# A change to a kernel

A Trainium2 kernel in raw Bass. Each change is traced through the code before it is run; then its result is given, and at the end why.

## The inputs

From the reference program:

~~~python
kernel_name = 'mk_flamingo_gated_d2_seqx_r8_0cca89'
~~~

The reference program's inputs, by name, type and shape:

~~~text
x: float32 [2, 512, 128]
ctx_1024: float32 [2, 32, 128]
mask_Bx1xSxS2_bk1: bool [2, 1, 512, 32]
g_xattn: float32 [2]
g_ffn: float32 [2]
L0_xattn_Wq: float32 [128, 128]
L0_xattn_bq: float32 [128]
L0_xattn_Wk: float32 [128, 128]
L0_xattn_bk: float32 [128]
L0_xattn_Wv: float32 [128, 128]
L0_xattn_bv: float32 [128]
L0_xattn_Wo: float32 [128, 128]
L0_xattn_bo: float32 [128]
L0_ffn_gamma1: float32 [128]
L0_ffn_Wq: float32 [128, 128]
L0_ffn_bq: float32 [128]
L0_ffn_Wdown: float32 [128, 64]
L0_ffn_bdown: float32 [64]
L0_ffn_Wup: float32 [64, 256]
L0_ffn_bup: float32 [256]
L0_ffn_Wo: float32 [128, 128]
L0_ffn_bo: float32 [128]
L0_ffn_gamma2: float32 [128]
L0_ffn_Wg: float32 [128, 8]
L0_ffn_bg: float32 [8]
L0_ffn_We: float32 [8, 128, 128]
L1_xattn_Wq: float32 [128, 128]
L1_xattn_bq: float32 [128]
L1_xattn_Wk: float32 [128, 128]
L1_xattn_bk: float32 [128]
L1_xattn_Wv: float32 [128, 128]
L1_xattn_bv: float32 [128]
L1_xattn_Wo: float32 [128, 128]
L1_xattn_bo: float32 [128]
L1_ffn_Wr: float32 [128, 64]
L1_ffn_br: float32 [64]
L1_ffn_Wup: float32 [64, 128, 32]
L1_ffn_bup: float32 [64, 32]
L1_ffn_Wgate: float32 [64, 128, 32]
L1_ffn_bgate: float32 [64, 32]
L1_ffn_Wdown: float32 [64, 32, 128]
L1_ffn_bdown: float32 [64, 128]
~~~

## The kernel

This version passes the check below. Parts that the changes do not touch are left out, as marked.

~~~python
from contextlib import ExitStack
import concourse.bass as bass
from concourse import mybir
ALU = mybir.AluOpType
ACT = mybir.ActivationFunctionType
AX = mybir.AxisListType
F32 = mybir.dt.float32
F32R = mybir.dt.float32r
U8 = mybir.dt.uint8
def at_least(eng, sem, value):
    if value > 0:
        eng.wait_ge(sem, value)
class Steps:
    def __init__(self, eng, sem):
        self.eng, self.sem, self.n = eng, sem, 0
    def mark(self, ins):
        ins.then_inc(self.sem, 1)
        self.n += 1
        return self.n
    def wait(self, n=None):
        self.eng.wait_ge(self.sem, self.n if n is None else n)
def gated_layers(nc, a, out):
    B, S, D = a["x"].shape
    C = a["ctx_1024"].shape[1]
    HD = 8
    H = D // HD
    T = B * S
    P = 128
    NT = T // P
    TB = S // P
    L = a["L0_ffn_Wdown"].shape[1]
    E0 = a["L0_ffn_We"].shape[0]
    E1, _, EH = a["L1_ffn_Wup"].shape
    G = 64
    NG = T // G
    BUDGET = NG * 16
    NC = E1 * EH // P
    EC = P // EH
    CH = P // C
    HC = H // CH
    HC9 = HD + 1
    SC = float(HD) ** -0.5
    HALF = T // 2
    GH = HALF // G
    assert P == D and B == 2 and HALF == S == 512 and 2 * E1 == P and H * C == 512
    with ExitStack() as ctx:
        def sb(name, shape, dt=F32):
            return ctx.enter_context(nc.sbuf_tensor(name, shape, dt))
        def bank(name):
            return ctx.enter_context(nc.psum_tensor(name, [P, 512], F32))
        def sem(name):
            return ctx.enter_context(nc.semaphore(name))
# ... lines 53 to 87 left out
        sel = sb("sel", [P, 2, NC, P], F32R)
# ... lines 89 to 92 left out
        def shared(*dims):
            n = 1
            for d in dims:
                n *= d
            part = early[:, taken[0]:taken[0] + n]
            taken[0] += n
            assert taken[0] <= NC * T
            names = "abc"[:len(dims)]
            return part.rearrange(f"p ({' '.join(names)}) -> p {' '.join(names)}", **dict(zip(names, dims)))
# ... lines 102 to 112 left out
        mv = sb("mv", [P, 4 * NT, 2])
        lnv = sb("lnv", [P, 4 * NT])
        rstd = sb("rstd", [P, 4 * NT])
# ... lines 116 to 148 left out
        rmx = sb("rmx", [P, NT])
        rex = sb("rex", [P, 2, E1])
        rsum = sb("rsum", [P, NT])
        rrec = sb("rrec", [P, NT])
        rsc = sb("rsc", [P, TB, 2, E1])
        rT = sb("rT", [P, HALF])
        sort = [sb(f"sort{i}", [P, HALF]) for i in (0, 1)]
# ... lines 156 to 167 left out
        silu = sb("silu", [P, 4, HALF])
        sel_f32 = silu[:, :, :].rearrange("p a t -> p (a t)")
        gsb = sb("gsb", [P, 3, HALF])
        fsr = sb("fsr", [P, 2, HALF], F32R)
# ... lines 172 to 180 left out
        BC = (pS0, pS1, pTA, pTB)
# ... lines 182 to 196 left out
        consts = sem("consts")
        sel_done = sem("sel_done")
        pool_steps = sem("pool_steps")
        vec_steps = sem("vec_steps")
# ... lines 201 to 207 left out
        part_ps = sem("part_ps")
        part_read = sem("part_read")
        wkv_done = sem("wkv_done")
        vblk_done = sem("vblk_done")
# ... lines 212 to 214 left out
        stats = sem("stats")
        rstd_done = sem("rstd_done")
        y_done = sem("y_done")
        yT_ps = sem("yT_ps")
        yT_done = sem("yT_done")
        q_ps = sem("q_ps")
# ... lines 221 to 225 left out
        eT_done = sem("eT_done")
        o_ps = sem("o_ps")
        o_done = sem("o_done")
        oT_ps = sem("oT_ps")
        oT_done = sem("oT_done")
        w_ps = sem("w_ps")
        w_read = sem("w_read")
        qkv_done = sem("qkv_done")
        mulqk = sem("mulqk")
        redqk = sem("redqk")
        sB_done = sem("sB_done")
        eB_done = sem("eB_done")
        sumB = sem("sumB")
        mulav = sem("mulav")
        mulav_vec = sem("mulav_vec")
        yB_ready = sem("yB_ready")
        yB_done = sem("yB_done")
        xp_done = sem("xp_done")
        hgate_done = sem("hgate_done")
        hgT_ps = sem("hgT_ps")
        hgT_done = sem("hgT_done")
        redav = sem("redav")
        h2_done = sem("h2_done")
        h2T_ps = sem("h2T_ps")
        h2T_done = sem("h2T_done")
        gl_ps = sem("gl_ps")
        gmx_done = sem("gmx_done")
        gex_done = sem("gex_done")
        moe_ps = sem("moe_ps")
        moe_read = sem("moe_read")
        rmx_done = sem("rmx_done")
# ... lines 257 to 260 left out
        up_ps = sem("up_ps")
        gate_ps = sem("gate_ps")
        silu_done = sem("silu_done")
        gsb_done = sem("gsb_done")
        hg_pool = sem("hg_pool")
        hg_dve = sem("hg_dve")
        pick_vec = sem("pick_vec")
        pick_ps = sem("pick_ps")
        allgs_done = sem("allgs_done")
        fs_done = sem("fs_done")
        bc_ps = sem("bc_ps")
        h_done = sem("h_done")
        down_ps = sem("down_ps")
        fT_done = sem("fT_done")
        res_ps = sem("res_ps")
        res_done = sem("res_done")
        BO0, BOF, BO1, BV0, BV1, BQKV = (i * D for i in range(6))
        BG = BQKV + 3 * D
        BR = BG + E0
        SCHEDULE = []
        for stage, lead, last in (("A", 4, NT + 1), ("B", 4, NT + 2), ("C", 4, NT + 1), ("D", 3, NT)):
            new = [(stage, i) for i in range(-lead, last + 1)]
            if SCHEDULE:
                old, SCHEDULE = SCHEDULE[-lead:], SCHEDULE[:-lead]
                new = [step for pair in zip(old, new[:lead]) for step in pair] + new[lead:]
            SCHEDULE += new
        PARTS = 6
        HP = 11
        UNITS = [(c, b) for c in range(NC) for b in range(2)]
        def on_dve(u):
            return u % 4 == 3
        def dve_units(u):
            return u // 4
        def pool_units(u):
            return u - u // 4
        SORT = []
        k = 2
        while k <= HALF:
            SORT.append((k, None))
            j = k // 4
# ... lines 301 to 304 left out
        MERGE = [(HALF, HALF // 2), (HALF, HALF // 4), (HALF, HALF // 8)]
# ... lines 306 to 308 left out
        def _(sp):
            def col(name):
                return a[name].rearrange("(n a) -> n a", a=1)
            def row(name):
                return a[name].rearrange("(a n) -> a n", a=1)
            def attention_weight(l, i):
                sp.dma_start(w_in[l][:, i, :], a[f"L{l}_xattn_" + ("Wq", "Wk", "Wv", "Wo")[i]]).then_inc(
                    ld_w[l][int(i != 1)], 16)
# ... lines 317 to 340 left out
            for i, w in enumerate(("bup", "bgate")):
                sp.dma_start(bug_in[i * NC:(i + 1) * NC, :],
                             a["L1_ffn_" + w].rearrange("(c j) h -> c (j h)", j=EC)).then_inc(ld_bug, 16)
            for name, at, n in (("L0_ffn_bq", BQKV, D), ("L0_ffn_bo", BOF, D), ("L0_ffn_bg", BG, E0),
                                ("L1_xattn_bo", BO1, D), ("L1_ffn_br", BR, E1)):
                sp.dma_start(brow[0:1, at:at + n], row(name)).then_inc(ld_rows[2], 16)
            mr = a["mask_Bx1xSxS2_bk1"].rearrange("b o (t p) c -> p (b o t) c", p=P)
# ... lines 348 to 350 left out
            sp.dma_start(wgate[:, :, :], a["L1_ffn_Wgate"].rearrange("e d h -> d e h")).then_inc(ld_up, 16)
            sp.dma_start(wdn[:, :, :], a["L1_ffn_Wdown"].rearrange("(c j) h d -> (j h) c d", j=EC)).then_inc(ld_up, 16)
            sp.wait_ge(bdn_zero, 2)
            for b in range(2):
                sp.dma_start(bdn[b * E1:(b + 1) * E1, b, :], a["L1_ffn_bdown"]).then_inc(ld_up, 16)
            orr = out.rearrange("b (t p) d -> p (b t) d", p=P)
            for b in range(2):
                sp.wait_ge(res_done, TB * (b + 1))
                sp.dma_start(orr[:, b * TB:(b + 1) * TB, :], res[:, b * TB:(b + 1) * TB, :]).then_inc(stored, 16)
            sp.wait_ge(stored, 32)
        @block.gpsimd
        def _(pool):
            steps = Steps(pool, pool_steps)
            def mask_from(tile, value, *selects):
                steps.mark(nc.gpsimd.memset(tile, value))
                for op, fill, base, pattern, mult in selects:
                    steps.wait()
                    steps.mark(nc.gpsimd.affine_select(out=tile, in_=tile, compare_op=op, fill=fill, base=base,
                                                       pattern=pattern, channel_multiplier=mult))
            mask_from(ident[:, :], 0.0, (ALU.not_equal, 1.0, 0, [[-1, P]], 1))
            steps.wait()
            nc.gpsimd.memset(neg[:, :], -1e9).then_inc(consts, 1)
            mask_from(row0[:, :], 0.0, (ALU.not_equal, 1.0, 0, [[0, P]], 1))
            mask_from(jmask[:, :], 1.0, (ALU.is_ge, 0.0, 0, [[-C, CH]], 1),
                      (ALU.is_ge, 0.0, C - 1, [[C, CH]], -1))
            mask_from(headmask[:, :], 1.0, (ALU.is_ge, 0.0, 0, [[-HD, H]], 1),
                      (ALU.is_ge, 0.0, HD - 1, [[HD, H]], -1))
            steps.wait()
            nc.gpsimd.memset(ones[:, :], 1.0).then_inc(consts, 1)
            def block_keys(l):
                pool.wait_ge(kT_done[l], 1)
                for b in range(B):
                    nc.gpsimd.tensor_tensor(
                        kblk[l][:, b, :, :],
                        kT[l][:, b * C:(b + 1) * C].unsqueeze(1).to_broadcast([P, H, C]),
                        headmask[:, :].unsqueeze(2).to_broadcast([P, H, C]), ALU.mult).then_inc(kblk_done, 1)
            block_keys(0)
            pool.wait_ge(ld_ffn0, 16 * 10)
            nc.gpsimd.tensor_scalar(wqkv[:, 0:D], fq_in[:, :], gam[:, 0:1], None, ALU.mult).then_inc(scaled0, 1)
            nc.gpsimd.tensor_scalar(wg[:, :], wg[:, :], gam[:, 1:2], None, ALU.mult).then_inc(scaled0, 1)
            we2 = we[:, :, :].rearrange("p e f -> p (e f)")
            pool.wait_ge(tg_done, 1)
            nc.gpsimd.tensor_scalar(we2, we2, gam[:, 1:2], tg[:, 2:3], ALU.mult, ALU.mult).then_inc(scaled0, 1)
            mask_from(swap[:, :], 0.0, (ALU.not_equal, 1.0, E1, [[-1, P]], 1), (ALU.not_equal, 1.0, -E1, [[-1, P]], 1))
            mask_from(samehalf[:, :].rearrange("p (b e) -> p b e", b=2), 1.0,
                      (ALU.is_ge, 0.0, 0, [[-E1, 2], [0, E1]], 1), (ALU.is_ge, 0.0, E1 - 1, [[E1, 2], [0, E1]], -1))
            mask_from(low2high[:, :].rearrange("p (b e) -> p b e", b=2), 1.0,
                      (ALU.is_ge, 0.0, E1 - 1, [[0, 2], [0, E1]], -1), (ALU.is_ge, 0.0, -1, [[1, 2], [0, E1]], 0))
            mask_from(upto[:, :], 1.0, (ALU.is_ge, 0.0, 0, [[1, P]], -1))
            steps.wait()
            steps.mark(nc.gpsimd.tensor_tensor(upto[:, :], upto[:, :], samehalf[:, :], ALU.mult))
            mask_from(high[:, :], 1.0, (ALU.is_ge, 0.0, -E1, [[0, 1]], 1))
            mask_from(halfcol[:, :], 1.0, (ALU.is_ge, 0.0, 0, [[-E1, 2]], 1), (ALU.is_ge, 0.0, E1 - 1, [[E1, 2]], -1))
            for b in range(2):
                mask_from(sel_f32.rearrange("p (c j h) -> p c j h", c=NC, j=EC), 0.0,
                          (ALU.not_equal, 1.0, -b * E1, [[-EC, NC], [-1, EC], [0, EH]], 1))
                steps.wait()
                nc.gpsimd.tensor_copy(sel[:, b, :, :].rearrange("p c q -> p (c q)"), sel_f32).then_inc(sel_done, 1)
                pool.wait_ge(sel_done, b + 1)
            block_keys(1)
            def mul_qk(t):
                pool.wait_ge(qkv_done, t + 1)
                at_least(pool, redqk, t - 1)
                q = qkv[:, t % 4, 0:D].rearrange("p (h d) -> p h d", h=H)
                k = qkv[:, t % 4, D:2 * D].rearrange("p (h d) -> p h d", h=H)
                nc.gpsimd.tensor_tensor(prod[:, t % 2, :].rearrange("p (h g d) -> p h g d", h=H, g=H),
                                        q.unsqueeze(2).to_broadcast([P, H, H, HD]),
                                        k.unsqueeze(1).to_broadcast([P, H, H, HD]), ALU.mult).then_inc(mulqk, 1)
            def mul_av(t):
                pool.wait_ge(eB_done, t + 1)
                at_least(pool, redav, t - 1)
                w = eB[:, t % 2, :].rearrange("p (h g) -> p h g", h=H)
                v = qkv[:, t % 4, 2 * D:3 * D].rearrange("p (d g) -> p d g", d=HD)
                nc.gpsimd.tensor_tensor(prov[:, t % 2, :].rearrange("p (h d g) -> p h d g", h=H, d=HD)[:, 0:HP],
                                        w[:, 0:HP].unsqueeze(2).to_broadcast([P, HP, HD, H]),
                                        v.unsqueeze(1).to_broadcast([P, HP, HD, H]), ALU.mult).then_inc(mulav, 1)
            for t in range(NT + 1):
                if t < NT:
                    mul_qk(t)
                if t >= 1:
                    mul_av(t - 1)
            for u, (c, b) in enumerate(UNITS):
                if not on_dve(u):
                    m = pool_units(u)
                    pool.wait_ge(gsb_done, m + 1)
                    if u < 4:
                        pool.wait_ge(rT_ps, 1)
                    nc.gpsimd.tensor_tensor(hg[:, c, b * HALF:(b + 1) * HALF], gsb[:, m % 3, :], silu[:, u % 4, :],
                                            ALU.mult).then_inc(hg_pool, 1)
        @block.scalar
        def _(act):
            steps = Steps(act, act_steps)
            def col(name):
                return a[name].rearrange("(n a) -> n a", a=1)
            for i, g in enumerate(("g_xattn", "g_ffn")):
                act.dma_start(gcol[:, 2 * i:2 * i + 2], a[g].partition_broadcast(P)).then_inc(ld_gate, 16)
            act.dma_start(bcol[:, 1:2], col("L0_xattn_bk")).then_inc(ld_b[0], 16)
# ... lines 448 to 455 left out
            def setup0():
                act.wait_ge(setup_ps, 3)
                nc.scalar.activation(wT[0][:, 0, :], pE[0][:, 0:D], ACT.Copy).then_inc(wT_done, 1)
                nc.scalar.activation(wT[0][:, 2:4, :].rearrange("p i n -> p (i n)"), pE[0][:, D:3 * D],
                                     ACT.Copy).then_inc(wT_done, 1)
                act.wait_ge(ld_b[0], 32)
                steps.mark(nc.scalar.mul(bqs[:, 0:1], bcol[:, 0:1], SC))
                steps.wait()
            def weights_ready(k):
                if k in (0, 1, 2, 4):
                    act.wait_ge(part_ps, k + 1)
                if k == 0:
                    nc.scalar.activation(wT[1][:, 0:3, :].rearrange("p i n -> p (i n)"), pTB[:, P:P + 3 * D],
                                         ACT.Copy).then_inc(part_read, 1)
                elif k == 1:
                    steps.mark(nc.scalar.activation(wT[1][:, 3, :], pTB[:, P:2 * P], ACT.Copy))
                    nc.scalar.activation(bug[:, :, :].rearrange("p i c -> p (i c)"), pTB[:, 2 * P:2 * P + 2 * NC],
                                         ACT.Copy).then_inc(part_read, 1)
                    act.wait_ge(ld_b[1], 32)
                    steps.mark(nc.scalar.mul(bqs[:, 1:2], bcol[:, 2:3], SC))
                elif k == 2:
                    nc.scalar.activation(kT[1][:, :], pTB[:, P:P + B * C], ACT.Identity, bias=bcol[:, 3:4]).then_inc(kT_done[1], 1)
                    nc.scalar.activation(wdT[:, :], pTB[0:L, 2 * P:2 * P + D], ACT.Copy).then_inc(part_read, 1)
                elif k == 4:
                    kv = pTB[:, P:P + 2 * D].rearrange("p (g k d) -> p k g d", g=H, k=2)
                    nc.scalar.activation(wqkv[:, D:2 * D].rearrange("p (g d) -> p g d", g=H), kv[:, 0], ACT.Copy,
                                         scale=gam[:, 0:1]).then_inc(wkv_done, 1)
                    nc.scalar.activation(wqkv[:, 2 * D:3 * D].rearrange("p (d g) -> p g d", g=H), kv[:, 1], ACT.Copy,
                                         scale=gam[:, 0:1]).then_inc(part_read, 1)
            std_step = {}
            def rstd_of(n):
                act.wait_ge(stats, n + 1)
                k = steps.mark(nc.scalar.activation(lnv[:, n:n + 1], mv[:, n, 1:2], ACT.Ln, bias=eps[:, 0:1]))
                if NT <= n < 2 * NT:
                    t = n - NT
                    k2 = steps.mark(nc.scalar.activation(lnu[:, t:t + 1], mv[:, n, 1:2], ACT.Ln,
                                                         bias=eps[:, 1:2], scale=1.0 + 1e-6))
                    steps.wait(k)
                    steps.mark(nc.scalar.activation(rstd[:, n:n + 1], lnv[:, n:n + 1], ACT.Exp, scale=-0.5))
                    steps.wait(k2)
                    std_step[t] = steps.n
                    nc.scalar.activation(ustd[:, t:t + 1], lnu[:, t:t + 1], ACT.Exp, scale=-0.5).then_inc(rstd_done, 1)
                else:
                    steps.wait(k)
                    nc.scalar.activation(rstd[:, n:n + 1], lnv[:, n:n + 1], ACT.Exp, scale=-0.5).then_inc(rstd_done, 1)
            def copy_yT(n):
                act.wait_ge(yT_ps, n + 1)
                if n < 3 * NT:
                    m = n - 2
                    if m >= 0:
                        if NT <= m < 2 * NT:
                            act.wait_ge(proj_ps, m + 1)
                        else:
                            act.wait_ge(q_ps, (m if m < NT else m - NT) + 1)
                    dst = yT[:, n % 2, :]
                else:
                    dst = yTD[:, (n - 3 * NT) * P:(n - 3 * NT + 1) * P]
                nc.scalar.activation(dst, pTA[:, 0:P], ACT.Copy).then_inc(yT_done, 1)
            def copy_oT(n):
                act.wait_ge(oT_ps, n + 1)
                at_least(act, w_ps, n - 1)
                nc.scalar.activation(oT[:, n % 2, :], pTB[:, 0:P], ACT.Copy).then_inc(oT_done, 1)
            def attention(l, i):
                base, k0 = 2 * l * NT, l * NT
                t = i
                if 0 <= t < NT:
                    k = k0 + t
                    act.wait_ge(e_shift, k + 1)
                    nc.scalar.activation(e[:, k % 2, :], e[:, k % 2, :], ACT.Exp).then_inc(e_done, 1)
                if l == 0 and 2 <= i <= PARTS + 1:
                    weights_ready(i - 2)
                t = i + 2
                if 0 <= t < NT:
                    n, k = base + t, k0 + t
                    act.wait_ge(q_ps, k + 1)
                    at_least(act, proj_ps, n - 1)
                    nc.scalar.activation(qT[:, k % 2, :], pTA[:, 256:256 + P], ACT.Identity,
                                         bias=bqs[:, l:l + 1], scale=SC).then_inc(q_done, 1)
                t = i
                if 0 <= t < NT:
                    k = k0 + t
                    act.wait_ge(eT_ps, k + 1)
                    at_least(act, o_ps, k - 1)
                    nc.scalar.activation(eT[:, k % 2, :], pE[k % 2][:, :], ACT.Copy).then_inc(eT_done, 1)
                if 0 <= i + 3 < NT:
                    copy_yT(base + i + 3)
                if 0 <= i - 1 < NT:
                    copy_oT(base + i - 1)
                if 0 <= i - 2 < NT:
                    rstd_of(base + NT + i - 2)
            def normalise(t):
                act.wait_ge(rstd_done, NT + t + 1)
                k = steps.mark(nc.scalar.activation(nmu[:, t:t + 1], ustd[:, t:t + 1], ACT.Copy, scale=negm[:, t:t + 1]))
                steps.wait(std_step[t])
                steps.mark(nc.scalar.activation(nmr[:, t:t + 1], rstd[:, NT + t:NT + t + 1], ACT.Copy, scale=negm[:, t:t + 1]))
                steps.wait(k)
                at_least(act, yT_ps, NT + t - 1)
                nc.scalar.activation(y[:, t % 2, :], x[:, t, :], ACT.Identity, bias=nmu[:, t:t + 1],
                                     scale=ustd[:, t:t + 1]).then_inc(yB_ready, 1)
                steps.wait(k + 1)
                nc.scalar.activation(yB[:, t, :], x[:, t, :], ACT.Identity, bias=nmr[:, t:t + 1],
                                     scale=rstd[:, NT + t:NT + t + 1]).then_inc(yB_done, 1)
            def heads(i):
                t = i - 2
                if 0 <= t < NT:
                    act.wait_ge(xp_done, t + 1)
                    steps.mark(nc.scalar.activation(sq[:, :], xp[:, t % 2, :], ACT.Square, accum_out=ssq[:, t:t + 1]))
                    steps.wait()
                    steps.mark(nc.scalar.activation(lns[:, t:t + 1], ssq[:, t:t + 1], ACT.Ln, bias=eps[:, 2:3], scale=1.0 / D))
                    steps.wait()
                    steps.mark(nc.scalar.activation(rms[:, t:t + 1], lns[:, t:t + 1], ACT.Exp, scale=-0.5))
                    steps.wait()
                    at_least(act, h2T_ps, t - 1)
                    nc.scalar.activation(h2[:, t % 2, :], xp[:, t % 2, :], ACT.Copy, scale=rms[:, t:t + 1]).then_inc(h2_done, 1)
                t = i + 2
                if 0 <= t < NT:
                    copy_yT(NT + t)
                t = i - 2
                if 0 <= t < NT:
                    act.wait_ge(h2T_ps, t + 1)
                    at_least(act, gl_ps, t)
                    nc.scalar.activation(h2T[:, :], pO[:, 0:P], ACT.Copy).then_inc(h2T_done, 1)
                t = i + 2
                if 0 <= t < NT:
                    act.wait_ge(proj_ps, NT + t + 1)
                    at_least(act, mulav, t - 3)
                    at_least(act, mulav_vec, t - 3)
                    nc.scalar.activation(qkv[:, t % 4, :], pS[t % 2][:, 0:3 * D], ACT.Copy).then_inc(qkv_done, 1)
                if 0 <= i < NT:
                    act.wait_ge(sB_done, i + 1)
                    at_least(act, mulav, i - 1)
                    at_least(act, mulav_vec, i - 1)
                    at_least(act, sumB, i - 1)
                    nc.scalar.activation(eB[:, i % 2, :], sB[:, i % 2, :], ACT.Exp, scale=SC).then_inc(eB_done, 1)
                t = i - 2
                if 0 <= t < NT:
                    act.wait_ge(gmx_done, t + 1)
                    nc.scalar.activation(gex[:, t % 2, :], pW[:, 256:256 + E0], ACT.Exp, bias=gmx[:, t:t + 1],
                                         accum_out=gsum[:, t:t + 1]).then_inc(gex_done, 1)
                if 0 <= i - 1 < NT:
                    copy_oT(NT + i - 1)
                if 0 <= t < NT:
                    act.wait_ge(gex_done, t + 1)
                    at_least(act, hgT_ps, 2 * t)
                    for k in range(E0):
                        ins = nc.scalar.activation(hgate[:, k, :], h2[:, t % 2, :], ACT.Copy, scale=gex[:, t % 2, k:k + 1])
                        if k % (E0 // 2) == E0 // 2 - 1:
                            ins.then_inc(hgate_done, 1)
                if 0 <= i + 4 < NT:
                    normalise(i + 4)
                if 0 <= t < NT:
                    for j in range(2):
                        act.wait_ge(hgT_ps, 2 * t + j + 1)
                        at_least(act, moe_ps, t)
                        nc.scalar.activation(hgateT[:, j * 512:(j + 1) * 512], pE[j][:, :], ACT.Copy).then_inc(hgT_done, 1)
                if 0 <= i - 3 < NT:
                    rstd_of(2 * NT + i - 3)
            def router(i):
                if 0 <= i + 2 < NT:
                    copy_yT(3 * NT + i + 2)
                if 0 <= i < NT:
                    act.wait_ge(rmx_done, i + 1)
                    at_least(act, rsc_done, i - 1)
                    nc.scalar.activation(rex[:, i % 2, :], pS[i % 2][:, 0:E1], ACT.Exp, bias=rmx[:, i:i + 1],
                                         accum_out=rsum[:, i:i + 1]).then_inc(rex_done, 1)
            for stage, i in SCHEDULE:
                if (stage, i) == ("A", -4):
                    act.wait_ge(eps_set, 3)
                    for n in range(TB):
                        rstd_of(n)
                    setup0()
                if (stage, i) == ("A", -1):
                    for n in range(TB, NT):
                        rstd_of(n)
                {"A": lambda i: attention(0, i), "B": heads, "C": lambda i: attention(1, i), "D": router}[stage](i)
            act.wait_ge(rT_ps, 1)
            nc.scalar.activation(rT[:, :], pTB[:, :], ACT.Copy).then_inc(rT_done, 1)
            for u, (c, b) in enumerate(UNITS):
                act.wait_ge(up_ps, u + 1)
                if u >= 4:
                    act.wait_ge(*((hg_dve, dve_units(u - 4) + 1) if on_dve(u) else (hg_pool, pool_units(u - 4) + 1)))
                nc.scalar.activation(silu[:, u % 4, :], pS[b][:, :], ACT.Silu, bias=bug[:, 0, c:c + 1]).then_inc(silu_done, 1)
                if not on_dve(u):
                    m = pool_units(u)
                    act.wait_ge(gate_ps, u + 1)
                    at_least(act, hg_pool, m - 2)
                    nc.scalar.activation(gsb[:, m % 3, :], pE[b][:, :], ACT.Identity, bias=bug[:, 1, c:c + 1]).then_inc(gsb_done, 1)
            act.wait_ge(pick_ps, 1)
            for b in range(2):
                nc.scalar.activation(allgs[:, b * HALF:(b + 1) * HALF], (pTA, pTB)[b][:, :], ACT.Copy).then_inc(allgs_done, 1)
            for b in range(2):
                act.wait_ge(down_ps, b + 1)
                nc.scalar.activation(fT[:, b * HALF:(b + 1) * HALF], pE[b][:, :], ACT.Copy).then_inc(fT_done, 1)
        @block.tensor
        def _(pe):
            mm = nc.tensor.matmul
            transpose = nc.tensor.transpose
            def bias(dst, row):
                return mm(dst, row0[:, :], row, start=False, stop=True)
            def values(l, b, dst):
                mm(dst, ctx4[:, b, :, :].rearrange("p j k -> p (j k)"), wT[l][:, 2, :], start=True, stop=False)
                at = (BV0, BV1)[l]
                return bias(dst, brow[:, at:at + D])
# ... lines 659 to 674 left out
            values(0, 1, pS1[:, 0:D]).then_inc(setup_ps, 1)
            def weights_ready(k):
                if k == 0:
                    pe.wait_ge(ld_w[1][0], 16)
                    pe.wait_ge(ld_w[1][1], 48)
                    for i in range(3):
                        m = transpose(pTB[:, P + i * D:P + (i + 1) * D], w_in[1][:, i, :], ident[:, :])
                elif k == 1:
                    pe.wait_ge(ld_bug, 32)
                    transpose(pTB[:, P:2 * P], w_in[1][:, 3, :], ident[:, :])
                    m = transpose(pTB[:, 2 * P:2 * P + 2 * NC], bug_in[:, :], ident[0:2 * NC, 0:2 * NC])
                elif k == 2:
                    pe.wait_ge(ld_ffn0, 16 * 10)
                    mm(pTB[:, P:P + B * C], wT[1][:, 1, :], ctxT[:, :])
                    m = transpose(pTB[0:L, 2 * P:2 * P + D], fdown_in[:, :], ident[:, :])
                elif k == 3:
                    pe.wait_ge(ld_rows[1], 16)
                    values(1, 0, pTB[:, P:P + D])
                    m = values(1, 1, pTB[:, P + D:P + 2 * D])
                elif k == 4:
                    m = mm(pTB[:, P:P + 2 * D], wdT[:, :], fup_in[:, :])
                elif k == 5:
                    m = mm(pTB[0:1, P:P + 2 * D], bdown_col[:, :], fup_in[:, :])
                m.then_inc(part_ps, 1)
            def queries_before(n):
                return min(n, NT) + min(max(n - 2 * NT, 0), NT)
            def transpose_y(n):
                if NT <= n < 2 * NT:
                    pe.wait_ge(yB_ready, n - NT + 1)
                else:
                    pe.wait_ge(y_done, (n if n < NT else n - NT) + 1)
                if n == 0:
                    pe.wait_ge(kT_done[0], 1)
                at_least(pe, yT_done, n)
                at_least(pe, q_done, queries_before(n))
                transpose(pTA[:, 0:P], y[:, n % 2, :], ident[:, :]).then_inc(yT_ps, 1)
            def transpose_o(n):
                pe.wait_ge(o_done, n + 1)
                at_least(pe, oT_done, n)
                at_least(pe, part_read, min(n, PARTS))
                transpose(pTB[:, 0:P], o[:, n % 2, :], ident[:, :]).then_inc(oT_ps, 1)
            def project_o(n, w, bo):
                pe.wait_ge(oT_done, n + 1)
                at_least(pe, w_read, n)
                if NT < n < 2 * NT:
                    pe.wait_ge(gex_done, n - NT)
                elif n >= 2 * NT:
                    pe.wait_ge(gex_done, NT)
                mm(pW[:, 0:D], oT[:, n % 2, :], w, start=True, stop=False)
                bias(pW[:, 0:D], bo).then_inc(w_ps, 1)
            def scores_bank_free(n):
                if n < 2:
                    pe.wait_ge(vblk_done, 2)
                    return
                st, t = divmod(n - 2, NT)
                pe.wait_ge(*((e_shift, t + 1), (qkv_done, t + 1), (e_shift, NT + t + 1), (rex_done, t + 1))[st])
            def attention(l, i):
                base, k0 = 2 * l * NT, l * NT
                t = i
                if 0 <= t < NT:
                    k = k0 + t
                    pe.wait_ge(e_done, k + 1)
                    at_least(pe, eT_done, k - 1)
                    if l == 1 and t < 2:
                        pe.wait_ge(hgT_done, 2 * NT)
                    for c in range(HC):
                        m = transpose(pE[k % 2][:, c * P:(c + 1) * P], e[:, k % 2, c * P:(c + 1) * P], ident[:, :])
                    m.then_inc(eT_ps, 1)
                if 0 <= i + 3 < NT:
                    transpose_y(base + i + 3)
                if 0 <= i - 1 < NT:
                    transpose_o(base + i - 1)
                t = i + 2
                if 0 <= t < NT:
                    n, k, b = base + t, k0 + t, t // TB
                    pe.wait_ge(q_done, k + 1)
                    scores_bank_free(n)
                    pe.wait_ge(kblk_done, 2 * l + b + 1)
                    mm(pS[n % 2][:, :], qT[:, k % 2, :],
                       kblk[l][:, b, :, :].rearrange("p h k -> p (h k)")).then_inc(proj_ps, 1)
                t = i
                if 0 <= t < NT:
                    n, k, b = base + t, k0 + t, t // TB
                    pe.wait_ge(eT_done, k + 1)
                    if l == 0:
                        at_least(pe, o_done, n)
                    elif t > 0:
                        pe.wait_ge(o_done, n)
                    else:
                        pe.wait_ge(moe_read, NT)
                        pe.wait_ge(h2T_done, NT)
                        pe.wait_ge(vblk_done, 4)
                    w9 = CH * HC9
                    for c in range(HC):
                        m = mm(pO[:, c * w9:(c + 1) * w9], eT[:, k % 2, c * P:(c + 1) * P],
                               vblk[l][:, b, c, :, :].rearrange("p j d -> p (j d)"))
                    m.then_inc(o_ps, 1)
                t = i + 3
                if 0 <= t < NT:
                    pe.wait_ge(yT_done, base + t + 1)
                    mm(pTA[:, 256:256 + P], wT[l][:, 0, :], yT[:, (base + t) % 2, :]).then_inc(q_ps, 1)
                if 0 <= i - 1 < NT:
                    at = (BO0, BO1)[l]
                    project_o(base + i - 1, wT[l][:, 3, :], brow[:, at:at + D])
                if l == 0 and 1 <= i <= PARTS:
                    weights_ready(i - 1)
            def heads(i):
                t = i - 2
                if 0 <= t < NT:
                    pe.wait_ge(h2_done, t + 1)
                    at_least(pe, h2T_done, t)
                    at_least(pe, moe_read, t - 1)
                    if t == 0:
                        pe.wait_ge(o_done, NT)
                    transpose(pO[:, 0:P], h2[:, t % 2, :], ident[:, :]).then_inc(h2T_ps, 1)
                t = i + 2
                if 0 <= t < NT:
                    transpose_y(NT + t)
                t = i - 2
                if 0 <= t < NT:
                    pe.wait_ge(h2T_done, t + 1)
                    at_least(pe, w_read, NT + t)
                    mm(pW[:, 256:256 + E0], h2T[:, :], wg[:, :], start=True, stop=False)
                    bias(pW[:, 256:256 + E0], brow[:, BG:BG + E0]).then_inc(gl_ps, 1)
                t = i + 2
                if 0 <= t < NT:
                    n = NT + t
                    pe.wait_ge(yT_done, n + 1)
                    scores_bank_free(n)
                    mm(pS[n % 2][:, 0:3 * D], yT[:, n % 2, :], wqkv[:, :], start=True, stop=False)
                    bias(pS[n % 2][:, 0:3 * D], brow[:, BQKV:BQKV + 3 * D]).then_inc(proj_ps, 1)
                if 0 <= i - 1 < NT:
                    transpose_o(NT + i - 1)
                    project_o(NT + i - 1, fo[:, :], brow[:, BOF:BOF + D])
                t = i - 2
                if 0 <= t < NT:
                    for j in range(2):
                        pe.wait_ge(hgate_done, 2 * t + j + 1)
                        at_least(pe, hgT_done, 2 * t)
                        if t == 0:
                            pe.wait_ge(eT_done, NT)
                        for k in range(E0 // 2):
                            m = transpose(pE[j][:, k * P:(k + 1) * P], hgate[:, j * E0 // 2 + k, :], ident[:, :])
                        m.then_inc(hgT_ps, 1)
                    at_least(pe, moe_read, t)
                    for k in range(E0):
                        if k % (E0 // 2) == 0:
                            pe.wait_ge(hgT_done, 2 * t + 1 + k // (E0 // 2))
                        m = mm(pO[:, P:2 * P], hgateT[:, k * P:(k + 1) * P], we[:, k, :], start=k == 0, stop=k == E0 - 1)
                    m.then_inc(moe_ps, 1)
            def router(i):
                t = i + 2
                if 0 <= t < NT:
                    n = 3 * NT + t
                    transpose_y(n)
                    pe.wait_ge(yT_done, n + 1)
                    scores_bank_free(n)
                    mm(pS[n % 2][:, 0:E1], yTD[:, t * P:(t + 1) * P], wr[:, :], start=True, stop=False)
                    bias(pS[n % 2][:, 0:E1], brow[:, BR:BR + E1]).then_inc(proj_ps, 1)
            for stage, i in SCHEDULE:
                if (stage, i) == ("B", -2):
                    pe.wait_ge(wkv_done, 1)
                    pe.wait_ge(part_read, PARTS)
                    pe.wait_ge(scaled0, 3)
                    pe.wait_ge(ld_rows[2], 16 * 5)
                    pe.wait_ge(ld_ffn1, 16)
                {"A": lambda i: attention(0, i), "B": heads, "C": lambda i: attention(1, i), "D": router}[stage](i)
            def transpose_scores():
                pe.wait_ge(rsc_done, NT)
                for j in range(TB):
                    m = transpose(pTB[:, j * P:(j + 1) * P], rsc[:, j, :, :].rearrange("p b e -> p (b e)"), ident[:, :])
                m.then_inc(rT_ps, 1)
# ... lines 847 to 849 left out
            for u, (c, b) in enumerate(UNITS):
                cols = yTD[:, b * HALF:(b + 1) * HALF]
                at_least(pe, silu_done, u - 1)
                mm(pS[b][:, :], wup[:, c * EC:(c + 1) * EC, :].rearrange("p j h -> p (j h)"), cols).then_inc(up_ps, 1)
                if u == 0:
                    transpose_scores()
                if u >= 2:
                    pe.wait_ge(*((hg_dve, dve_units(u - 2) + 1) if on_dve(u - 2) else (gsb_done, pool_units(u - 2) + 1)))
                mm(pE[b][:, :], wgate[:, c * EC:(c + 1) * EC, :].rearrange("p j h -> p (j h)"), cols).then_inc(gate_ps, 1)
            pe.wait_ge(pick_vec, 1)
            pe.wait_ge(rT_done, 1)
# ... lines 861 to 878 left out
            pe.wait_ge(hg_pool, pool_units(len(UNITS)))
            pe.wait_ge(sel_done, 2)
            pe.wait_ge(allgs_done, 2)
            pe.wait_ge(fs_done, 2)
            def spread(u):
                c, b = UNITS[u]
                at_least(pe, h_done, u - 3)
                for part in range(2):
                    m = mm(BC[u % 4][:, :], sel[:, b, c, :], fsr[:, part, :], start=part == 0, stop=part == 1)
                m.then_inc(bc_ps, 1)
            for u in range(2):
# ... lines 890 to 893 left out
            for u, (c, b) in enumerate(UNITS):
# ... lines 895 to 897 left out
                mm(pE[b][:, :], wdn[:, c, :], hg[:, c, b * HALF:(b + 1) * HALF], start=c == 0, stop=False)
                if c == NC - 1:
                    mm(pE[b][:, :], bdn[:, b, :], fs[:, :], start=False, stop=True).then_inc(down_ps, 1)
            pe.wait_ge(h_done, len(UNITS))
# ... lines 902 to 908 left out
        def _(dve):
# ... lines 910 to 912 left out
            for k, val in enumerate((1e-5, 1e-11, 1e-6)):
                v.memset(eps[:, k:k + 1], val).then_inc(eps_set, 1)
            v.memset(bdn[E1:P, 0, :], 0.0).then_inc(bdn_zero, 1)
            v.memset(bdn[0:E1, 1, :], 0.0).then_inc(bdn_zero, 1)
            def masked_values(l, b, src):
                vv = src.rearrange("p (c j d) -> p c j d", c=HC, j=CH)
                v.tensor_copy(vblk[l][:, b, :, :, HD], jmask[:, :].unsqueeze(1).to_broadcast([P, HC, CH]))
                v.tensor_tensor(vblk[l][:, b, :, :, 0:HD], vv,
                                jmask[:, :].unsqueeze(1).unsqueeze(3).to_broadcast([P, HC, CH, HD]),
                                ALU.mult).then_inc(vblk_done, 1)
            def setup0():
                dve.wait_ge(setup_ps, 1)
                v.tensor_copy(ctxT[:, :], pO[:, 0:B * C]).then_inc(ctx_done, 1)
                v.tensor_copy(ctx4[:, :, :, :], pO[:, 0:B * C].rearrange("p (b k) -> p b k", b=B).unsqueeze(2)
                              .to_broadcast([P, B, CH, C])).then_inc(ctx_done, 1)
                dve.wait_ge(setup_ps, 2)
                v.tensor_copy(wT[0][:, 1, :], pE[1][:, 0:D]).then_inc(wk_done, 1)
            def weights_ready(k):
                if k in (3, 5):
                    dve.wait_ge(part_ps, k + 1)
                if k == 3:
                    for b in range(B):
                        masked_values(1, b, pTB[:, P + b * D:P + (b + 1) * D])
                    dve.wait_ge(vblk_done, 4)
                    v.memset(scale3[:, 0, 0:1], 0.0).then_inc(part_read, 1)
                elif k == 5:
                    dve.wait_ge(ld_ffn0, 16 * 10)
                    kvp = pTB[0:1, P:P + 2 * D].rearrange("p (g k d) -> p k g d", g=H, k=2)
                    kvb = bup_row[:, :].rearrange("p (g k d) -> p k g d", g=H, k=2)
                    steps.mark(v.tensor_tensor(brow[0:1, BQKV + D:BQKV + 2 * D].rearrange("p (g d) -> p g d", g=H),
                                               kvp[:, 0], kvb[:, 0], ALU.add))
                    steps.wait()
                    v.tensor_tensor(brow[0:1, BQKV + 2 * D:BQKV + 3 * D].rearrange("p (d g) -> p g d", g=H),
                                    kvp[:, 1], kvb[:, 1], ALU.add).then_inc(part_read, 1)
            def statistics(*tiles):
                for n in tiles:
                    at_least(dve, stats, n - TB + 1)
                    steps.mark(v.bn_stats(st6[:, n % TB, :], x[:, n % NT, :]))
                first = steps.n - len(tiles) + 1
                for k, n in enumerate(tiles):
                    steps.wait(first + k)
                    if NT <= n < 2 * NT:
                        steps.mark(v.bn_aggr(mv[:, n, :], st6[:, n % TB, :]))
                        steps.wait()
                        v.tensor_scalar(negm[:, n - NT:n - NT + 1], mv[:, n, 0:1], -1.0, None, ALU.mult).then_inc(stats, 1)
                    else:
                        v.bn_aggr(mv[:, n, :], st6[:, n % TB, :]).then_inc(stats, 1)
            def normalise(n):
                t = n % NT
                dve.wait_ge(rstd_done, n + 1)
                at_least(dve, yT_ps, n - 1)
                v.tensor_scalar(y[:, n % 2, :], x[:, t, :], mv[:, n, 0:1], rstd[:, n:n + 1],
                                ALU.subtract, ALU.mult).then_inc(y_done, 1)
            def attention(l, i):
                base, k0 = 2 * l * NT, l * NT
                t = i
                if 0 <= t < NT:
                    n, k = base + t, k0 + t
                    s3 = pS[n % 2][:, :].rearrange("p (h k) -> p h k", h=H)
                    dve.wait_ge(proj_ps, n + 1)
                    if l == 1:
                        if t == 0:
                            dve.wait_ge(ld_mask, 16)
                        steps.mark(v.copy_predicated(s3, maskt[:, t, :].unsqueeze(1).to_broadcast([P, H, C]),
                                                     neg[:, :].unsqueeze(2).to_broadcast([P, H, C])))
                        steps.wait()
                    steps.mark(v.tensor_reduce(mx[:, k % 2, :], s3, AX.X, ALU.max))
                    steps.wait()
                    at_least(dve, eT_ps, k - 1)
                    v.tensor_tensor(e[:, k % 2, :].rearrange("p (h k) -> p h k", h=H), s3,
                                    mx[:, k % 2, :].unsqueeze(2).to_broadcast([P, H, C]),
                                    ALU.subtract).then_inc(e_shift, 1)
                if l == 0 and 2 <= i <= PARTS + 1:
                    weights_ready(i - 2)
                t = i - 1
                if 0 <= t < NT:
                    n, k = base + t, k0 + t
                    o9 = pO[:, 0:H * HC9].rearrange("p (h d) -> p h d", h=H)
                    dve.wait_ge(o_ps, k + 1)
                    if l == 0:
                        steps.mark(v.tensor_scalar(den[:, k % 2, :], o9[:, :, HD], 1e-10, None, ALU.add))
                        steps.wait()
                        steps.mark(v.reciprocal(rec[:, k % 2, :], den[:, k % 2, :]))
                    else:
                        steps.mark(v.reciprocal(rec[:, k % 2, :], o9[:, :, HD]))
                    steps.wait()
                    at_least(dve, oT_ps, n - 1)
                    v.tensor_tensor(o[:, n % 2, :].rearrange("p (h d) -> p h d", h=H), o9[:, :, 0:HD],
                                    rec[:, k % 2, :].unsqueeze(2).to_broadcast([P, H, HD]),
                                    ALU.mult).then_inc(o_done, 1)
                t = i - 2
                if 0 <= t < NT:
                    n = base + t
                    dve.wait_ge(w_ps, n + 1)
                    v.scalar_tensor_tensor(out=x[:, t, :], in0=pW[:, 0:D], scalar=tg[:, l:l + 1], in1=x[:, t, :],
                                           op0=ALU.mult, op1=ALU.add).then_inc(w_read, 1)
                    dve.wait_ge(w_read, n + 1)
                    statistics(n + NT)
                if 0 <= i + 4 < NT:
                    normalise(base + i + 4)
            def heads(i):
                if 0 <= i < NT:
                    dve.wait_ge(mulqk, i + 1)
                    v.tensor_reduce(sB[:, i % 2, :], prod[:, i % 2, :].rearrange("p (s d) -> p s d", d=HD),
                                    AX.X, ALU.add).then_inc(redqk, 1)
                    s3 = sB[:, i % 2, :].rearrange("p (h g) -> p h g", h=H)
                    dve.wait_ge(redqk, i + 1)
                    steps.mark(v.tensor_reduce(mx[:, i % 2, :], s3, AX.X, ALU.max))
                    steps.wait()
                    v.tensor_tensor(s3, s3, mx[:, i % 2, :].unsqueeze(2).to_broadcast([P, H, H]),
                                    ALU.subtract).then_inc(sB_done, 1)
                t = i - 2
                if 0 <= t < NT:
                    dve.wait_ge(gl_ps, t + 1)
# ... lines 1027 to 1052 left out
                if 0 <= t < NT:
                    dve.wait_ge(gex_done, t + 1)
                    steps.mark(v.reciprocal(grec[:, t:t + 1], gsum[:, t:t + 1]))
                    dve.wait_ge(moe_ps, t + 1)
                    dve.wait_ge(h2T_done, min(t + 2, NT))
                    steps.wait()
                    v.scalar_tensor_tensor(out=x[:, t, :], in0=pO[:, P:2 * P], scalar=grec[:, t:t + 1], in1=x[:, t, :],
# ... lines 1060 to 1074 left out
            def router(i):
                if 0 <= i < NT:
                    dve.wait_ge(proj_ps, 3 * NT + i + 1)
                    v.tensor_reduce(rmx[:, i:i + 1], pS[i % 2][:, 0:E1], AX.X, ALU.max, negate=True).then_inc(rmx_done, 1)
                if 0 <= i + 3 < NT:
                    normalise(3 * NT + i + 3)
# ... lines 1081 to 1092 left out
            v.tensor_scalar(kT[0][:, :], pTA[:, 0:B * C], bcol[:, 1:2], None, ALU.add).then_inc(kT_done[0], 1)
            for stage, i in SCHEDULE:
                if (stage, i) == ("A", -2):
                    dve.wait_ge(ld_x[1], 16)
                    statistics(*range(TB, NT))
# ... lines 1098 to 1101 left out
                    dve.wait_ge(tg_done, 1)
                {"A": lambda i: attention(0, i), "B": heads, "C": lambda i: attention(1, i), "D": router}[stage](i)
            done = [0]
            def hidden(share):
                while done[0] < int(share * dve_units(len(UNITS))):
                    u = 4 * done[0] + 3
                    c, b = UNITS[u]
                    dve.wait_ge(gate_ps, u + 1)
                    dve.wait_ge(silu_done, u + 1)
                    v.scalar_tensor_tensor(out=hg[:, c, b * HALF:(b + 1) * HALF], in0=pE[b][:, :],
                                           scalar=bug[:, 1, c:c + 1], in1=silu[:, u % 4, :],
                                           op0=ALU.add, op1=ALU.mult).then_inc(hg_dve, 1)
                    done[0] += 1
# ... lines 1115 to 1194 left out
            steps.wait()
            v.tensor_reduce(st2[:, 2:3], gsel, AX.X, ALU.min).then_inc(pick_vec, 1)
            dve.wait_ge(pick_ps, 5)
            thr, room, need = st2[:, 6:7], st2[:, 7:8], st2[:, 1:2]
# ... lines 1199 to 1223 left out
            dve.wait_ge(fs_done, 1)
            v.tensor_tensor(fsr[:, 1, :], fs[:, :], fsr[:, 0, :].bitcast(F32), ALU.subtract).then_inc(fs_done, 1)
            dve.wait_ge(hg_pool, pool_units(len(UNITS)))
            for u, (c, b) in enumerate(UNITS):
# ... lines 1228 to 1246 left out
def kernel(**inputs):
# ... lines 1248 to 1253 left out
    for name, value in inputs.items():
        arr = _np.ascontiguousarray(value)
        arrays[f"in_{name}"] = arr
        args[name] = nc.dram_tensor(f"in_{name}", arr.shape, _mybir.dt.from_np(arr.dtype), kind="ExternalInput").ap()
    out = nc.dram_tensor("out_0", inputs["x"].shape, _mybir.dt.float32, kind="ExternalOutput").ap()
# ... lines 1259 to 1262 left out
~~~

## The check

Each version is built for the chip and then run in the instruction-level simulator with its race detector on. The run must end, and the outputs must be finite and agree with the reference within bounds. A version can fail by a data race, a semaphore race, a deadlock, NaN or inf, wrong values, a read of memory that it has not written, or a refusal by the build. The simulator fills memory that was never written with NaN and refuses most reads of bytes that still belong to an earlier tile.

## Change 1, to the kernel above

~~~diff
--- before.py
+++ after.py
@@ -238,6 +238,7 @@
         sumB = sem("sumB")
         mulav = sem("mulav")
         mulav_vec = sem("mulav_vec")
+        yC_done = sem("yC_done")
         yB_ready = sem("yB_ready")
         yB_done = sem("yB_done")
         xp_done = sem("xp_done")
@@ -278,11 +279,11 @@
         BG = BQKV + 3 * D
         BR = BG + E0
         SCHEDULE = []
-        for stage, lead, last in (("A", 4, NT + 1), ("B", 4, NT + 2), ("C", 4, NT + 1), ("D", 3, NT)):
+        for stage, lead, last, beside in (("A", 4, NT + 1, 0), ("B", 4, NT + 2, 6), ("C", 4, NT + 1, 6), ("D", 3, NT, 6)):
             new = [(stage, i) for i in range(-lead, last + 1)]
             if SCHEDULE:
-                old, SCHEDULE = SCHEDULE[-lead:], SCHEDULE[:-lead]
-                new = [step for pair in zip(old, new[:lead]) for step in pair] + new[lead:]
+                old, SCHEDULE = SCHEDULE[-beside:], SCHEDULE[:-beside]
+                new = [step for pair in zip(old, new[:beside]) for step in pair] + new[beside:]
             SCHEDULE += new
         PARTS = 6
         HP = 11
@@ -401,12 +402,6 @@
             steps.mark(nc.gpsimd.tensor_tensor(upto[:, :], upto[:, :], samehalf[:, :], ALU.mult))
             mask_from(high[:, :], 1.0, (ALU.is_ge, 0.0, -E1, [[0, 1]], 1))
             mask_from(halfcol[:, :], 1.0, (ALU.is_ge, 0.0, 0, [[-E1, 2]], 1), (ALU.is_ge, 0.0, E1 - 1, [[E1, 2]], -1))
-            for b in range(2):
-                mask_from(sel_f32.rearrange("p (c j h) -> p c j h", c=NC, j=EC), 0.0,
-                          (ALU.not_equal, 1.0, -b * E1, [[-EC, NC], [-1, EC], [0, EH]], 1))
-                steps.wait()
-                nc.gpsimd.tensor_copy(sel[:, b, :, :].rearrange("p c q -> p (c q)"), sel_f32).then_inc(sel_done, 1)
-                pool.wait_ge(sel_done, b + 1)
             block_keys(1)
             def mul_qk(t):
                 pool.wait_ge(qkv_done, t + 1)
@@ -424,11 +419,27 @@
                 nc.gpsimd.tensor_tensor(prov[:, t % 2, :].rearrange("p (h d g) -> p h d g", h=H, d=HD)[:, 0:HP],
                                         w[:, 0:HP].unsqueeze(2).to_broadcast([P, HP, HD, H]),
                                         v.unsqueeze(1).to_broadcast([P, HP, HD, H]), ALU.mult).then_inc(mulav, 1)
+            def normalise_c(t):
+                n = 2 * NT + t
+                pool.wait_ge(rstd_done, n + 1)
+                pool.wait_ge(yT_ps, n - 1)
+                nc.gpsimd.tensor_scalar(y[:, n % 2, :], x[:, t, :], mv[:, n, 0:1], rstd[:, n:n + 1],
+                                        ALU.subtract, ALU.mult).then_inc(yC_done, 1)
             for t in range(NT + 1):
                 if t < NT:
                     mul_qk(t)
                 if t >= 1:
                     mul_av(t - 1)
+                if t >= NT - 2:
+                    normalise_c(t - NT + 2)
+            for t in range(3, NT):
+                normalise_c(t)
+            for b in range(2):
+                mask_from(sel_f32.rearrange("p (c j h) -> p c j h", c=NC, j=EC), 0.0,
+                          (ALU.not_equal, 1.0, -b * E1, [[-EC, NC], [-1, EC], [0, EH]], 1))
+                steps.wait()
+                nc.gpsimd.tensor_copy(sel[:, b, :, :].rearrange("p c q -> p (c q)"), sel_f32).then_inc(sel_done, 1)
+                pool.wait_ge(sel_done, b + 1)
             for u, (c, b) in enumerate(UNITS):
                 if not on_dve(u):
                     m = pool_units(u)
@@ -522,8 +533,8 @@
                     k = k0 + t
                     act.wait_ge(e_shift, k + 1)
                     nc.scalar.activation(e[:, k % 2, :], e[:, k % 2, :], ACT.Exp).then_inc(e_done, 1)
-                if l == 0 and 2 <= i <= PARTS + 1:
-                    weights_ready(i - 2)
+                if l == 0 and 1 <= i <= PARTS:
+                    weights_ready(i - 1)
                 t = i + 2
                 if 0 <= t < NT:
                     n, k = base + t, k0 + t
@@ -629,6 +640,7 @@
                         rstd_of(n)
                 {"A": lambda i: attention(0, i), "B": heads, "C": lambda i: attention(1, i), "D": router}[stage](i)
             act.wait_ge(rT_ps, 1)
+            act.wait_ge(sel_done, 2)
             nc.scalar.activation(rT[:, :], pTB[:, :], ACT.Copy).then_inc(rT_done, 1)
             for u, (c, b) in enumerate(UNITS):
                 act.wait_ge(up_ps, u + 1)
@@ -701,8 +713,10 @@
             def transpose_y(n):
                 if NT <= n < 2 * NT:
                     pe.wait_ge(yB_ready, n - NT + 1)
+                elif 2 * NT <= n < 3 * NT:
+                    pe.wait_ge(yC_done, n - 2 * NT + 1)
                 else:
-                    pe.wait_ge(y_done, (n if n < NT else n - NT) + 1)
+                    pe.wait_ge(y_done, (n if n < NT else n - 2 * NT) + 1)
                 if n == 0:
                     pe.wait_ge(kT_done[0], 1)
                 at_least(pe, yT_done, n)
@@ -711,7 +725,7 @@
             def transpose_o(n):
                 pe.wait_ge(o_done, n + 1)
                 at_least(pe, oT_done, n)
-                at_least(pe, part_read, min(n, PARTS))
+                at_least(pe, part_read, min(n + 1, PARTS))
                 transpose(pTB[:, 0:P], o[:, n % 2, :], ident[:, :]).then_inc(oT_ps, 1)
             def project_o(n, w, bo):
                 pe.wait_ge(oT_done, n + 1)
@@ -776,8 +790,8 @@
                 if 0 <= i - 1 < NT:
                     at = (BO0, BO1)[l]
                     project_o(base + i - 1, wT[l][:, 3, :], brow[:, at:at + D])
-                if l == 0 and 1 <= i <= PARTS:
-                    weights_ready(i - 1)
+                if l == 0 and 0 <= i < PARTS:
+                    weights_ready(i)
             def heads(i):
                 t = i - 2
                 if 0 <= t < NT:
@@ -982,8 +996,8 @@
                     v.tensor_tensor(e[:, k % 2, :].rearrange("p (h k) -> p h k", h=H), s3,
                                     mx[:, k % 2, :].unsqueeze(2).to_broadcast([P, H, C]),
                                     ALU.subtract).then_inc(e_shift, 1)
-                if l == 0 and 2 <= i <= PARTS + 1:
-                    weights_ready(i - 2)
+                if l == 0 and 1 <= i <= PARTS:
+                    weights_ready(i - 1)
                 t = i - 1
                 if 0 <= t < NT:
                     n, k = base + t, k0 + t
@@ -1008,7 +1022,7 @@
                                            op0=ALU.mult, op1=ALU.add).then_inc(w_read, 1)
                     dve.wait_ge(w_read, n + 1)
                     statistics(n + NT)
-                if 0 <= i + 4 < NT:
+                if l == 0 and 0 <= i + 4 < NT:
                     normalise(base + i + 4)
             def heads(i):
                 if 0 <= i < NT:
~~~

### Trace

1. Hunks in order.
- New semaphore `yC_done`.
- `SCHEDULE`: overlap width becomes `beside` = 0, 6, 6, 6 instead of `lead`; this affects the issue order of ACT, PE and DVE.
- Pool: the `sel` build (`sel_f32` inside `silu`, `sel`, `sel_done`) moves behind the head products.
- Pool: new `normalise_c(t)` writes `y[n % 2]` from `x`, `mv`, `rstd`, three calls inside the loop and five after.
- ACT: `weights_ready` one trip earlier; new `act.wait_ge(sel_done, 2)` before `rT` and `silu`.
- PE: `transpose_y` waits `yC_done` for n = 16..23 and `y_done` n-2*NT+1 for n >= 24.
- PE: `transpose_o` waits `part_read` n+1; `weights_ready(i)` at A0..A5 (pTB).
- DVE: `weights_ready` one trip earlier; `normalise` only for l == 0.

2. Schedule by hand. T = 1024, NT = 8, TB = 4. A gives -4..9, B -4..10, C -4..9, D -3..8. Result: ..A4 B-4 A5 B-3 A6 B-2 A7 B-1 A8 B0 A9 B1.., B5 C-4 B6 C-3 B7 C-2 B8 C-1 B9 C0 B10 C1.., C4 D-3 C5 D-2 C6 D-1 C7 D0 C8 D1 C9 D2... With beside 0 the first stage takes no slice, since `SCHEDULE` is empty. All zips have six pairs, so no step is lost. ACT, PE and DVE share the list.

3. Are the counters still in order? `transpose_y`: A ends n=7 at A4, B starts n=8 at B-2, ends n=15 at B5, C starts n=16 at C-3 (after B6), ends C4, D starts n=24 at D-2 (after C5). `proj_ps`: A ends at A5, B-2 follows A6; B ends at B5, C-2 follows B7; C ends at C5, D-2 is the next step. `rstd_of`: A9 gives n=15, B3..B10 give 16..23, C2 gives 24. `project_o` and `transpose_o`: A8, then B1; B8, then C1. All indices ascend, so tile counts keep their meaning.

4. Does the A/B overlap deadlock? ACT B-4 `normalise(0)` needs `rstd_done` 9, issued at A2, and `yT_ps` 7, from PE A3. PE B-2 `scores_bank_free(8)` needs `e_shift` 7 from DVE A6; B-1 needs `e_shift` 8 from DVE A7, whose `eT_ps` 6 comes from PE A5. ACT B-1 `normalise(3)` needs `yT_ps` 10, from PE B-1, which needs `yB_ready` 2 from ACT B-3. At ACT B1, t=5 needs `rstd_done` 14, from A7. DVE B0 waits `mulqk` 1, fed by `qkv_done` 1 at ACT B-2, before A9's `w_ps` 8 from PE A8. Every arrow here points backwards in the list or stays within one step.

5. B/C overlap. PE C0 waits `hgT_done` 16, from ACT B9 (t=i-2=7). Its pO matmul waits `moe_read` 8. The DVE block raising it is partly left out; even at B10, DVE C0 before it only needs `proj_ps` 17 (PE C-2), `ld_mask` 16 (a load) and `eT_ps` 7, so DVE reaches B10 while PE waits. ACT C0 needs `eT_ps` 9, which PE issues before that wait, and `yT_ps` 20, also earlier in PE C0. `h2T_done` 8 comes from B9. pE and pO stay guarded by `pe.wait_ge(hgT_done, 2 * NT)` and `pe.wait_ge(moe_read, NT)`.

6. C/D overlap. PE D-2, n=24, writes pS0 after `e_shift` 15, which is DVE C6; PE is still before C6. DVE C6 starts with `proj_ps` 23 (PE C4) and `eT_ps` 13 (PE C4); the preceding DVE D-2 `normalise(25)` needs `yT_ps` 24 (PE C4). No cycle. D-1 needs `e_shift` 16: DVE C7, `eT_ps` 14 from PE C5; DVE D-1 needs `yT_ps` 25, transposed at PE D-2. PE D0, n=26, needs `rex_done` 1 from ACT D0, after `rmx_done` 1, from `proj_ps` 25 at PE D-2. ACT D0 first does `copy_yT(26)`, whose transpose PE issues before its bank wait. It closes.

7. `normalise_c`, orders and values. At Pool t=6: after `mul_av(5)` (`eB_done` 6, ACT B5), c(0) needs `rstd_done` 17 (ACT B3) and `yT_ps` 15 (n=14, PE B4). t=7: c(1) needs 18 (B4) and `yT_ps` 16 (PE B5). t=8: c(2), after `eB_done` 8 (ACT B7), needs `yT_ps` 17, PE C-3, which needs from Pool only `yC_done` 1. PE C-2 needs c(1), after ACT B6; PE C-1 needs c(2), after B7 and before B8 ends. Last: c(7) needs `rstd_done` 24 (ACT B10) and `yT_ps` 22 (n=21 at C2); its user is PE C4. Could c(1) hold back work needed earlier? `mul_av(7)` serves steps after B7, and c(1) depends on nothing past B5.

8. Data hazards of `normalise_c`. Who wrote `mv[:, n]` and `rstd`? `bn_aggr(...).then_inc(stats, 1)`, then ACT waits `stats` before raising `rstd_done`. Could DVE overwrite `x[t]` at C(t+2) before Pool reads it? DVE waits `w_ps` n+1, whose chain passes through `transpose_y(n)` and `yC_done`. The `y` slot: `yT_ps` n-1 means transpose n-2 finished. DVE's later `normalise(24)` waits `yT_ps` 23, so transpose 22, hence Pool's write, is complete. The operands are SBUF only with two fp32 [P,1] scalars; the Trainium skill bars GPSIMD from PSUM, and Pool `tensor_scalar` with two pointer scalars is used on `we2`. Each core reads its own partitions, so the skill's warning on consecutive Pool instructions across cores does not bite.

9. `y_done` counts. DVE now raises it 8 times in A, none in C, then for D: n=24 needs 24-16+1 = 9, n=31 needs 16. `normalise(24+t)` runs at D(t-3), its transpose at D(t-2). Correct.

10. `weights_ready` one trip early. PE A0 writes pTB from column 128; could setup still use the bank? The setup lines are left out, but PE A0 already waited `e_done` 1 and `eT_done` 1, after DVE's and ACT's setup work. `transpose_o(0)` at A1 waits `part_read` 1, from ACT A1, which precedes its `copy_oT(0)`. Middle: PE A3 part 3 follows `project_o(2)`'s `oT_done` 3, so ACT no longer reads columns 0:128; DVE A4 reads part 3 before its o tile, and `transpose_o(3)` waits `part_read` 4. Last: part 5 at PE A5 after `part_read` 5; DVE A6 reads; `transpose_o(5)` waits 6. Data: part 2 uses `wT[1]` after `part_read` 1, part 4 uses `wdT` after 3. Bank sharing closes in both directions.

11. The `sel` move. `sel_f32` is `silu`'s storage: does ACT write `silu` too soon? `act.wait_ge(sel_done, 2)` stands before the loop. Pool gets there after c(7), needing nothing from ACT's tail. The copy of b=0 is awaited by `pool.wait_ge(sel_done, b + 1)` before refill. PE waits `sel_done` 2 before `sel`.

12. Forecast. Some storage aliases and parts of heads and router are left out; the printed lines show no overlap. The riskiest new access is Pool's write of `y[n % 2]`, closed by `pool.wait_ge(yT_ps, n - 1)` and `yC_done`; next is PE's early pTB write, closed by `part_read` n+1. No fault was found, so a pass is expected.

Verdict before the run: it passes the check (chance of passing: 86 in 100).

### Result

The version passed the check.

## Why change 1 passed

A near version failed with a data race:

~~~text
RaceCondition: Single-core race (core 0)
WRITE(silu) without proper synchronization with prior op READ(silu) which is Pool instruction #71, but this WRITE is only synchronized with Pool instructions through #65.
Prior Instruction I-248 :  PL TensorCopy wait:S[pool_steps]>=31 out=[dt.float32r@sel_set+2048:[[4096, 128], [1, 2048]]] in=[dt.float32@silu_set:[[2048, 128], [1, 2048]]]  update:S[sel_done]++1
Current Instruction I-1155 : ACT Activation wait:S[up_ps]>=1 out=[dt.float32@silu_set:[[2048, 128], [1, 512]]] in=[dt.float32@pS0_set:[[512, 128], [1, 512]], dt.float32@bug_set:[[32, 128], [1, 1]], 1, 0] func=ActivationFunctionType.Silu  update:S[silu_done]++1
~~~

From that version to this one:

~~~diff
--- before.py
+++ after.py
@@ -641,4 +641,5 @@
                 {"A": lambda i: attention(0, i), "B": heads, "C": lambda i: attention(1, i), "D": router}[stage](i)
             act.wait_ge(rT_ps, 1)
+            act.wait_ge(sel_done, 2)
             nc.scalar.activation(rT[:, :], pTB[:, :], ACT.Copy).then_inc(rT_done, 1)
             for u, (c, b) in enumerate(UNITS):
~~~

The easiest place to break is the moved `sel` build. `sel_f32` is a view of `silu`, and Pool now builds it after `normalise_c(7)`, beside ACT's tail. ACT's first `ACT.Silu` write waits `rT_ps` and `up_ps`, and neither is reached from the Pool copies.

The added `act.wait_ge(sel_done, 2)` stands before the `UNITS` loop. Each copy carries `.then_inc(sel_done, 1)`, so a value of 2 means both reads of `silu` are complete.

The near version lacks only this line. Its message pairs the TensorCopy I-248, writing `sel_set+2048` (the b = 1 half), with ACT I-1155, the first Silu into slot 0. ACT was synchronized through Pool #65 and the copy is #71. The six Pool instructions from #66 to #71 are likely two rounds of memset, `affine_select` and copy, which would make #65 `normalise_c(7)`.

The rule comes from the message, and the Trainium skill's architecture page agrees: engines run in parallel and only semaphores order them. In the earlier kernel the build stood before `block_keys(1)`. There `pool.wait_ge(sel_done, b + 1)` preceded the `kblk_done` increments that PE awaits, so later ACT work was ordered behind the copies.

On a chip the near version could spoil `sel`; this is not run.

The trace in hindsight. The forecast was right. Step 11 decided it: it asked whether ACT writes `silu` too soon and closed that with `act.wait_ge(sel_done, 2)`, exactly the line the near version lacks.

Steps 5 and 10 touch left-out lines: the DVE block that raises `moe_read`, and the setup code that step 10 asked about. Step 12 leaves open the unseen storage aliases. For the simulator, the pass settles those doubts, including the wider overlaps and the early pTB writes; it settles nothing about the chip. Step 12 ranked the `y[n % 2]` write and the pTB write as riskiest, while the run that failed points to `silu`, which step 11 had already closed.

To carry over. When a scratch build that borrows another buffer's storage is moved later on its engine, check that the buffer's next writer on another engine waits for the last read of the scratch, since the old position may have ordered it through a later increment.
